# A change to a kernel

A Trainium2 kernel in raw Bass. Each change is traced through the code before it is run; then its result is given, and at the end why.

## The inputs

From the reference program:

~~~python
kernel_name = 'mk_hybrid_d2_jaxref_r8_ea5b22'
~~~

The reference program's inputs, by name, type and shape:

~~~text
L0_attn_a_hidden_states: float32 [2, 1024, 128]
L0_attn_a_attention_mask: float32 [4, 128]
L0_attn_a_rel_embeddings: float32 [64, 128]
L0_attn_a_Wq: float32 [128, 128]
L0_attn_a_bq: float32 [128]
L0_attn_a_Wk: float32 [128, 128]
L0_attn_a_bk: float32 [128]
L0_attn_a_Wv: float32 [128, 128]
L0_attn_a_bv: float32 [128]
L0_attn_a_Wo: float32 [128, 128]
L0_attn_a_bo: float32 [128]
L0_attn_a_ln_scale: float32 [128]
L0_attn_a_ln_bias: float32 [128]
L0_attn_b_Wz: float32 [128, 128]
L0_attn_b_bz: float32 [128]
L0_attn_b_Wx: float32 [128, 128]
L0_attn_b_bx: float32 [128]
L0_attn_b_WB: float32 [128, 16]
L0_attn_b_bB: float32 [16]
L0_attn_b_WC: float32 [128, 16]
L0_attn_b_bC: float32 [16]
L0_attn_b_Wdt: float32 [128, 128]
L0_attn_b_bdt: float32 [128]
L0_attn_b_A_log: float32 [128, 16]
L0_attn_b_Wout: float32 [128, 128]
L0_attn_b_bout: float32 [128]
L0_ffn_wqkv: float32 [2, 128, 1536]
L0_ffn_q_scale: float32 [2, 64]
L0_ffn_k_scale: float32 [2, 64]
L0_ffn_wo: float32 [2, 512, 128]
L0_ffn_ln_g: float32 [2, 128]
L0_ffn_ln_b: float32 [2, 128]
L0_ffn_w1: float32 [2, 128, 682]
L0_ffn_b1: float32 [2, 682]
L0_ffn_w2: float32 [2, 341, 128]
L0_ffn_b2: float32 [2, 128]
L1_attn_a_Wq: float32 [128, 256]
L1_attn_a_Wk: float32 [128, 256]
L1_attn_a_Wv: float32 [128, 256]
L1_attn_a_Wo: float32 [256, 128]
L1_attn_a_lambda_q1: float32 [16, 8]
L1_attn_a_lambda_k1: float32 [16, 8]
L1_attn_a_lambda_q2: float32 [16, 8]
L1_attn_a_lambda_k2: float32 [16, 8]
L1_attn_a_rms_scale: float32 [16]
L1_attn_b_w_qkv: float32 [6, 128, 384]
L1_attn_b_w_out: float32 [6, 128, 128]
L1_attn_b_b_out: float32 [6, 128]
L1_attn_b_gamma: float32 [6, 128]
L1_attn_b_beta: float32 [6, 128]
L1_ffn_w_gate: int32 [384, 128]
L1_ffn_w_up: int32 [384, 128]
L1_ffn_w_down: int32 [128, 384]
~~~

## The kernel

This version passes the check below. Parts that the changes do not touch are left out, as marked.

~~~python
import math
from contextlib import ExitStack, contextmanager
import numpy as np
import concourse.bass as bass
from concourse import mybir
F32 = mybir.dt.float32
BF16 = mybir.dt.bfloat16
I32 = mybir.dt.int32
ALU = mybir.AluOpType
ACT = mybir.ActivationFunctionType
AX = mybir.AxisListType
P = 128
D = 128
TOK = 2048
NT = TOK // P
NCH = TOK // 512
class Stage:
    def __init__(self, nc, tag):
        self.nc, self.tag, self.stack, self.sems = nc, tag, ExitStack(), []
    def sb(self, name, shape, dt=F32):
        return self.stack.enter_context(self.nc.sbuf_tensor(f"{self.tag}_{name}", shape, dt))
    def ps(self, name, shape, dt=F32):
        return self.stack.enter_context(self.nc.psum_tensor(f"{self.tag}_{name}", shape, dt))
    def sem(self, name):
        s = self.nc.alloc_semaphore(name=f"{self.tag}_{name}")
        self.sems.append(s)
        return s
# ... lines 28 to 31 left out
    st = Stage(nc, tag)
# ... lines 33 to 36 left out
def layer_norm(nc, st, x, out, eps, tag=""):
# ... lines 38 to 72 left out
def transpose_all(nc, st, x, xT, ident, pt, tag=""):
    turned = st.sem("turned" + tag)
    kept = st.sem("kept" + tag)
# ... lines 76 to 89 left out
HEADS = 16
HD = D // HEADS
SEQ = 1024
BATCH = TOK // SEQ
QT = SEQ // P
# ... lines 95 to 127 left out
def attn_a(nc, x, d, cst):
    G = BATCH * HEADS
# ... lines 130 to 134 left out
        ident = cst["ident"]
# ... lines 136 to 144 left out
    ident = cst["ident"]
# ... lines 146 to 148 left out
        banks = st.ps("banks", [P, 8, 512])
# ... lines 150 to 170 left out
        loaded = st.sem("loaded")
        filled = st.sem("filled")
# ... lines 173 to 177 left out
        table_mm, table_ready = st.sem("table_mm"), st.sem("table_ready")
# ... lines 179 to 343 left out
def since(eng, sem, value):
    if not isinstance(value, int) or value > 0:
        eng.wait_ge(sem, value)
def attn_a_heads(nc, cst, ctx, vh, qh, kh, tab, win):
    ident = cst["ident"]
    G = BATCH * HEADS
    NSTEP = 2 * QT
    PAIRS = QT // 2
    with stage(nc, "ah") as st:
# ... lines 353 to 360 left out
        probT = st.sb("probT", [P, 2, QT, P])
# ... lines 362 to 366 left out
        rinv = st.sb("rinv", [P, 2, QT])
        masks = st.sb("masks", [P, 2, P])
        scores = st.ps("scores", [P, 2, 2, 512])
        turned = st.ps("turned", [P, QT, P])
# ... lines 371 to 383 left out
        pv_done, out_kept, gathered = st.sem("pv_done"), st.sem("out_kept"), st.sem("gathered")
# ... lines 385 to 390 left out
        with nc.Block() as block:
# ... lines 392 to 420 left out
            def _(pe):
# ... lines 422 to 429 left out
                def base(s):
                    par, t = s // QT, s % QT
                    lo = t * P
# ... lines 433 to 453 left out
                def turn(n, s):
                    pe.wait_ge(probs_ready, n + 1)
                    since(pe, kept_a, n)
                    since(pe, kept_v, n)
                    for kt in range(QT):
                        mm = pe.transpose(turned[:, kt, :], prob[:, s % 2, kt * P:(kt + 1) * P], ident[:])
                    mm.then_inc(probs_turned, 1)
                def times_v(n, s, g):
                    if s % QT == 0:
                        pe.wait_ge(v_placed, g + 1)
                    pe.wait_ge(kept_a, n + 1)
                    pe.wait_ge(kept_v, n + 1)
                    since(pe, out_kept, n)
                    for kt in range(QT):
                        r = kt % 4 * 32
                        mm = pe.matmul(outp[r:r + VCOLS, :], v_s[:, s // QT, kt, :], probT[:, s % 2, kt, :],
                                       start=kt < 4, stop=kt >= 4, tile_position=(0, r), skip_group_check=True)
                    mm.then_inc(pv_done, 1)
# ... lines 472 to 516 left out
            def _(dve):
# ... lines 518 to 540 left out
                def run(i, first, last):
                    for s in range(NSTEP):
# ... lines 543 to 545 left out
                        lo, hi = max(t * P - 64, 0), min(t * P + 192, SEQ)
# ... lines 547 to 596 left out
def attn_a_finish(nc, x, d, cst, xn, ctx):
    ident = cst["ident"]
    with stage(nc, "af") as st:
        wo = st.sb("wo", [D, D])
# ... lines 601 to 604 left out
        banks = st.ps("banks", [P, 4, 512])
        loaded = st.sem("loaded")
        turned, kept, projected = st.sem("turned"), st.sem("kept"), st.sem("projected")
        summed, biased = st.sem("summed"), st.sem("biased")
        scaled, shifted, added = st.sem("scaled"), st.sem("shifted"), st.sem("added")
        with nc.Block() as block:
            @block.sync
            def _(sp):
                sp.dma_start(wo[:], d["L0_attn_a_Wo"]).then_inc(loaded, 16)
                for i, name in enumerate(("bo", "ln_scale", "ln_bias")):
                    src = d["L0_attn_a_" + name].rearrange("(o n) -> o n", o=1).to_broadcast([P, D])
                    sp.dma_start(rows[:, i, :], src).then_inc(loaded, 16)
            @block.tensor
            def _(pe):
                for t in range(NT):
                    b, qt = t // QT, t % QT
                    if t >= 2:
                        pe.wait_ge(kept, t - 1)
                    src = ctx[:, qt, b * HEADS:(b + 1) * HEADS, :].rearrange("p g e -> p (g e)")
                    pe.transpose(banks[:, t % 2, 0:P], src, ident[:]).then_inc(turned, 1)
                    if t == 0:
                        pe.wait_ge(loaded, 64)
                    pe.wait_ge(kept, t + 1)
                    if t >= 2:
                        pe.wait_ge(summed, t - 1)
                    pe.matmul(banks[:, 2 + t % 2, 0:D], ctxT[:, t % 2, :], wo[:], start=True, stop=True).then_inc(projected, 1)
            @block.scalar
            def _(act):
                for t in range(NT):
                    act.wait_ge(turned, t + 1)
                    if t >= 2:
                        act.wait_ge(projected, t - 1)
                    act.activation(ctxT[:, t % 2, :], banks[:, t % 2, 0:P], ACT.Copy).then_inc(kept, 1)
            @block.vector
            def _(dve):
# ... lines 640 to 642 left out
                for t in range(NT):
                    dve.wait_ge(projected, t + 1)
                    dve.wait_ge(biased, t + 1)
                    dve.tensor_tensor(y[:, t, :], banks[:, 2 + t % 2, 0:D], xn[:, t, :], ALU.add).then_inc(summed, 1)
        layer_norm(nc, st, y, z, 1e-7)
        with nc.Block() as block:
            @block.vector
            def _(dve):
                for t in range(NT):
                    dve.tensor_tensor(z[:, t, :], z[:, t, :], rows[:, 1, :], ALU.mult).then_inc(scaled, 1)
                for t in range(NT):
                    dve.wait_ge(scaled, t + 1)
                    dve.tensor_tensor(z[:, t, :], z[:, t, :], rows[:, 2, :], ALU.add).then_inc(shifted, 1)
                for t in range(NT):
                    dve.wait_ge(shifted, t + 1)
                    dve.tensor_tensor(x[:, t, :], x[:, t, :], z[:, t, :], ALU.add).then_inc(added, 1)
FF_DEPTH = 2
FF_HEADS = 8
FF_HD = 64
FF_WIN = 64
FF_INNER = FF_HEADS * FF_HD
FF_PAIRS = FF_INNER // P
HID = int(D * 4 * 2 / 3)
HID_CUT = [(0, 128), (128, 256), (256, HID)]
NEG = -1e30
def ffn_constants():
    f4 = np.float32
    half = np.arange(0, FF_HD, 2, dtype=f4)
    inv_freq = (f4(1.0) / np.power(f4(10000.0), half / f4(FF_HD))).astype(f4)
    t = np.arange(SEQ, dtype=f4)
    freqs = t[:, None] * inv_freq[None, :]
    base = ((half + f4(0.4 * FF_HD)) / f4(1.4 * FF_HD)).astype(f4)
    power = ((t - SEQ // 2) / f4(FF_WIN // 2)).astype(f4)
    scale = np.power(base[None, :], power[:, None]).astype(f4)
# ... lines 677 to 679 left out
    tabs = np.stack([two(cos * scale), signed * two(scale), two(cos / scale), signed / two(scale)]).astype(f4)
    rot = tabs.reshape(4, QT, P, FF_HD).transpose(2, 0, 1, 3)
    m, i = np.arange(P)[None, :], (np.arange(P) % FF_WIN)[:, None]
    allowed = (m <= i + FF_WIN) & (m >= i)
    first = allowed & ((m >= FF_WIN) | (np.arange(P)[:, None] >= FF_WIN))
    mask = np.where(np.stack([allowed, first], axis=1), 0.0, NEG).astype(f4)
    shift = np.zeros((P, 2, P), f4)
    shift[np.arange(P - 1), 0, np.arange(1, P)] = 1
    shift[P - 1, 1, 0] = 1
    return {"rot": np.ascontiguousarray(rot), "local_mask": mask, "shift": shift}
def ffn(nc, x, d, cst, tag):
    with stage(nc, tag) as st:
        u = st.sb("u", [P, NT, D])
        layer_norm(nc, st, x, u, 1e-5)
        with nc.Fori(0, FF_DEPTH) as layer:
            ffn_attention(nc, u, d, cst, layer, tag + "a")
            ffn_glu(nc, u, d, cst, layer, tag + "g")
        added = st.sem("added")
        with nc.Block() as block:
            @block.vector
            def _(dve):
                dve.tensor_tensor(x[:], x[:], u[:], ALU.add).then_inc(added, 1)
def row_of(ap, n):
    return ap.rearrange("(o n) -> o n", o=1).to_broadcast([n, ap.shape[0]])
def ffn_attention(nc, u, d, cst, layer, tag):
    ident, shift = cst["ident"], cst["shift"]
    PAD = FF_WIN
    with stage(nc, tag) as st:
        qT = st.sb("qT", [P, FF_PAIRS, TOK])
        kT = st.sb("kT", [P, FF_PAIRS, PAD + TOK])
        v_own = st.sb("v_own", [P, NT, FF_HEADS, FF_HD + 1])
        v_prev = st.sb("v_prev", [P, NT, FF_HEADS, FF_HD + 1])
# ... lines 712 to 877 stand in the diff
        oTp = st.ps("oTp", [P, 512])
        projp = st.ps("projp", [P, 512])
        loaded, cast = st.sem("loaded"), st.sem("cast")
        scored, max_ready, lessened, probs_ready = (st.sem(n) for n in ("scored", "max_ready", "lessened", "probs_ready"))
        probs_turned, t_kept, pv_done, inverted, o_ready = (st.sem(n) for n in ("probs_turned", "t_kept", "pv_done", "inverted", "o_ready"))
        o_turned, oT_kept, projected, added = (st.sem(n) for n in ("o_turned", "oT_kept", "projected", "added"))
        with nc.Block() as block:
            @block.sync
            def _(sp):
                sp.dma_start(wo[:], d["L0_ffn_wo"][layer].rearrange("(c p) n -> p c n", p=P)).then_inc(loaded, 16)
                sp.dma_start(mask[:], d["local_mask"]).then_inc(loaded, 16)
            @block.tensor
            def _(pe):
                def score(t):
                    if t >= 1:
# ... lines 893 to 901 stand in the diff
                                k0 = t * P + w * FF_WIN
                                mm = pe.matmul(scores[w * 64:w * 64 + 64, b, h4 * P:(h4 + 1) * P],
                                               qT[rows, pair, t * P + w * 64:t * P + w * 64 + 64],
                                               kT[rows, pair, k0:k0 + P], start=False,
                                               stop=h4 == HB - 1, skip_group_check=True)
                    mm.then_inc(scored, 1)
                def turn(t):
                    pe.wait_ge(probs_ready, t + 1)
                    if t >= 1:
                        pe.wait_ge(t_kept, t)
                    for h in range(FF_HEADS):
                        mm = pe.transpose(turned[:, h // HB, h % HB * P:(h % HB + 1) * P], prob[:, t % 2, h, :], ident[:])
# ... lines 914 to 993 stand in the diff
                        mxv = mx[:, t % 2, :].rearrange("p (b h) -> p b h", b=2)
                        dve.tensor_reduce(mxv, sv, AX.X, ALU.max).then_inc(max_ready, 1)
                        dve.wait_ge(max_ready, t + 1)
                        if t >= 2:
                            dve.wait_ge(probs_ready, t - 1)
# ... lines 999 to 1008 stand in the diff
        h = st.sb("h", [P, NT, D])
        hT = st.sb("hT", [D, TOK])
        w1 = st.sb("w1", [D, 2 * HID])
        w2 = st.sb("w2", [P, 3, D])
        b1 = st.sb("b1", [P, 6])
        b2 = st.sb("b2", [P, D])
        affine = st.sb("affine", [D, 2])
        act_g = st.sb("act_g", [P, 2, 3, 512])
        hid = st.sb("hid", [P, 2, 3, 512])
        banks = st.ps("banks", [P, 8, 512])
        loaded = st.sem("loaded")
        shifted, kept, biased = st.sem("shifted"), st.sem("kept"), st.sem("biased")
        turned, hT_ready = st.sem("turned"), st.sem("hT_ready")
        a_done, g_done, gelu_done, hid_done = (st.sem(n) for n in ("a_done", "g_done", "gelu_done", "hid_done"))
        down_done, added = st.sem("down_done"), st.sem("added")
        with nc.Block() as block:
            @block.sync
            def _(sp):
                sp.dma_start(w1[:], d["L0_ffn_w1"][layer]).then_inc(loaded, 16)
                for j, (a, b) in enumerate(HID_CUT):
                    sp.dma_start(w2[0:b - a, j, :], d["L0_ffn_w2"][layer][a:b, :]).then_inc(loaded, 16)
                    for i in range(2):
                        src = d["L0_ffn_b1"][layer][i * HID + a:i * HID + b].rearrange("(p o) -> p o", o=1)
                        sp.dma_start(b1[0:b - a, 3 * i + j:3 * i + j + 1], src).then_inc(loaded, 16)
                sp.dma_start(b2[:], d["L0_ffn_b2"][bass.ts(layer, 1), :].to_broadcast([P, D])).then_inc(loaded, 16)
# ... lines 1034 to 1037 left out
            def _(pe):
                for t in range(NT):
                    if t >= 2:
                        pe.wait_ge(kept, t - 1)
                    first = t % QT == 0
                    mm = pe.matmul(banks[:, t % 2, 0:64], shift[:, 0, :], u[:, t, 64:D], start=True, stop=first)
                    if not first:
                        mm = pe.matmul(banks[:, t % 2, 0:64], shift[:, 1, :], u[:, t - 1, 64:D], start=False, stop=True)
                    mm.then_inc(shifted, 1)
            @block.scalar
            def _(act):
                act.activation(h[:, :, 0:64], u[:, :, 0:64], ACT.Copy)
            @block.vector
            def _(dve):
                for t in range(NT):
                    dve.wait_ge(shifted, t + 1)
                    dve.tensor_copy(h[:, t, 64:D], banks[:, t % 2, 0:64]).then_inc(kept, 1)
        layer_norm(nc, st, h, h, 1e-5)
        with nc.Block() as block:
            @block.tensor
            def _(pe):
                def turn(c):
                    for j in range(4):
                        mm = pe.transpose(banks[:, 6, j * P:(j + 1) * P], h[:, 4 * c + j, :], ident[:])
                    mm.then_inc(turned, 1)
# ... lines 1063 to 1070 left out
                for c in range(NCH):
# ... lines 1072 to 1083 left out
                    if c >= 1:
                        if c >= 2:
                            pe.wait_ge(added, c - 1)
                        down(c - 1)
                pe.wait_ge(added, NCH - 1)
# ... lines 1089 to 1099 left out
            def _(dve):
                b2v = b2[:].rearrange("p (o n) -> p o n", o=1).to_broadcast([P, NT, D])
                dve.tensor_tensor(u[:], u[:], b2v, ALU.add).then_inc(biased, 1)
                def keep_h(c):
                    dve.wait_ge(turned, c + 1)
                    dve.tensor_scalar(hT[:, c * 512:(c + 1) * 512], banks[:, 6, :], affine[:, 0:1], affine[:, 1:2],
                                      ALU.mult, ALU.add).then_inc(hT_ready, 1)
                def add(c):
                    dve.wait_ge(down_done, c + 1)
                    dve.wait_ge(biased, 1)
                    y = banks[:, 7, :].rearrange("p (t n) -> p t n", t=4)
                    dve.tensor_tensor(u[:, 4 * c:4 * c + 4, :], u[:, 4 * c:4 * c + 4, :], y, ALU.add).then_inc(added, 1)
                keep_h(0)
                for c in range(NCH):
                    if c + 1 < NCH:
                        keep_h(c + 1)
                    for j, (a, b) in enumerate(HID_CUT):
# ... lines 1117 to 1120 left out
                        dve.scalar_tensor_tensor(hid[0:b - a, c % 2, j, :], banks[0:b - a, j, :], b1[0:b - a, j:j + 1],
                                                 act_g[0:b - a, c % 2, j, :], ALU.add, ALU.mult).then_inc(hid_done, 1)
# ... lines 1123 to 1125 left out
NSTATE = 16
def attn_b(nc, x, d, cst):
    ident = cst["ident"]
# ... lines 1129 to 1132 left out
        banks = st.ps("banks", [P, 8, 512])
# ... lines 1134 to 1141 left out
def attn_b_prepare(nc, d, xT, banks, z, dt, dtx):
    with stage(nc, "bp") as st:
# ... lines 1144 to 1146 left out
        loaded, projected = st.sem("loaded"), st.sem("projected")
# ... lines 1148 to 1193 left out
def attn_b_scan(nc, d, xT, banks, dt, dtx, y):
    with stage(nc, "bs") as st:
# ... lines 1196 to 1203 left out
        loaded, repeated, a_exp, a_ready = (st.sem(n) for n in ("loaded", "repeated", "a_exp", "a_ready"))
# ... lines 1205 to 1207 left out
        with nc.Block() as block:
# ... lines 1209 to 1215 left out
            def _(pe):
                pe.wait_ge(repeated, 2)
                def project(i, k, bank, sem):
                    for c in range(2):
                        tok = (k // NSTATE) * SEQ + c * 512
                        mm = pe.matmul(banks[:, bank + c, :], wrep[:, i, k % NSTATE, :], xT[:, tok:tok + 512],
                                       start=True, stop=True)
                    mm.then_inc(sem, 1)
# ... lines 1224 to 1231 left out
            def _(act):
# ... lines 1233 to 1235 left out
                for k in range(N):
# ... lines 1237 to 1239 left out
                    act.activation(decay[:, k % 2, :], dt[:, tok:tok + SEQ], ACT.Exp,
                                   scale=a[:, k % NSTATE:k % NSTATE + 1]).then_inc(decay_ready, 1)
            @block.vector
            def _(dve):
                dve.wait_ge(loaded, 80)
                for i in range(2):
                    src = wrow[:, i, :].rearrange("p (n o) -> p n o", o=1).to_broadcast([D, NSTATE, D])
# ... lines 1247 to 1249 left out
                def feed(k):
                    tok, n = (k // NSTATE) * SEQ, k % NSTATE
                    dve.wait_ge(b_done, k + 1)
                    bank = 2 * (k % 2)
# ... lines 1254 to 1264 left out
                def weigh(k):
# ... lines 1266 to 1270 left out
                    bank = 4 + 2 * (k % 2)
# ... lines 1272 to 1293 left out
        loaded, gated, biased, projected, added = (st.sem(n) for n in ("loaded", "gated", "biased", "projected", "added"))
# ... lines 1295 to 1321 left out
DF_HD = 8
DF_V = 2 * DF_HD
LAMBDA_INIT = 0.8
DF_STACK = len(Q_PARTS) * DF_HD
def diff(nc, x, d, cst):
    G = BATCH * HEADS
# ... lines 1328 to 1337 left out
    ident = cst["ident"]
    WD = HEADS * DF_V
    with stage(nc, "dp") as st:
        banks = st.ps("banks", [P, 8, 512])
# ... lines 1342 to 1352 left out
        loaded, projected, evac = st.sem("loaded"), st.sem("projected"), st.sem("evac")
# ... lines 1354 to 1432 left out
def diff_heads(nc, cst, d, ctx, vh, qh, kh, neglam):
    ident = cst["ident"]
    G = BATCH * HEADS
# ... lines 1436 to 1440 left out
        mask = st.sb("mask", [P, P])
        maskb = st.sb("maskb", [P, P], BF16)
        identb = st.sb("identb", [P, P], BF16)
        prob = st.sb("prob", [P, 2, 2, SEQ])
        both = st.sb("both", [P, 2, SEQ])
        probT = st.sb("probT", [P, 2, QT, P])
# ... lines 1447 to 1451 left out
        rinv = st.sb("rinv", [P, 2, QT, 2])
        coef = st.sb("coef", [P, 2])
        scores = st.ps("scores", [P, 2, 2, 512])
        turned = st.ps("turned", [P, QT, P])
        outp = st.ps("outp", [P, 512])
        ctxp = st.ps("ctxp", [P, QT, DF_V])
        mask_loaded, cast = st.sem("mask_loaded"), st.sem("cast")
# ... lines 1459 to 1462 left out
        inverted, coef_ready, combined = st.sem("inverted"), st.sem("coef_ready"), st.sem("combined")
        probs_turned, kept_a, kept_v = st.sem("probs_turned"), st.sem("kept_a"), st.sem("kept_v")
        v_clear, v_placed = st.sem("v_clear"), st.sem("v_placed")
        pv_done, out_kept, gathered, ctx_kept = (st.sem(n) for n in ("pv_done", "out_kept", "gathered", "ctx_kept"))
# ... lines 1467 to 1508 left out
                def turn(n, s, g):
                    t = s % QT
                    pe.wait_ge(combined, n + 1)
                    since(pe, kept_a, n)
                    since(pe, kept_v, late(g, t))
                    for kt in range(t + 1):
                        mm = pe.transpose(turned[:, kt, :], both[:, s % 2, kt * P:(kt + 1) * P], ident[:])
                    mm.then_inc(probs_turned, 1)
                def times_v(n, s, g):
                    t = s % QT
                    if t == 0:
                        pe.wait_ge(v_placed, g + 1)
                    pe.wait_ge(kept_a, n + 1)
                    since(pe, kept_v, late(g, t + 1))
                    since(pe, out_kept, n)
                    for kt in range(t + 1):
                        r = kt % 4 * 32
                        mm = pe.matmul(outp[r:r + VCOLS, 0:P], v_s[:, s // QT, kt, :], probT[:, s % 2, kt, :],
                                       start=kt < 4, stop=kt + 4 > t, tile_position=(0, r), skip_group_check=True)
                    mm.then_inc(pv_done, 1)
# ... lines 1529 to 1650 left out
def diff_finish(nc, x, d, cst, ctx):
    ident = cst["ident"]
    G = BATCH * HEADS
    with stage(nc, "dz") as st:
        sq = st.sb("sq", [P, QT, G, DF_V])
        ms = st.sb("ms", [P, QT, G])
        srow = st.sb("srow", [P, DF_V])
        wo = st.sb("wo", [P, 2, D])
        oT = st.sb("oT", [P, 2, 2, P])
        banks = st.ps("banks", [P, 4, 512])
        loaded, squared, summed, meaned, rooted, inverted, s_ready, scaled, weighted = (st.sem(n) for n in (
            "loaded", "squared", "summed", "meaned", "rooted", "inverted", "s_ready", "scaled", "weighted"))
        turned, kept, projected, added = (st.sem(n) for n in ("turned", "kept", "projected", "added"))
# ... lines 1664 to 1723 left out
    ident = cst["ident"]
# ... lines 1725 to 1731 left out
        banks = st.ps("banks", [P, 8, 512])
        layer_norm(nc, st, x, xn, 1e-5)
        transpose_all(nc, st, xn, xT, ident, banks[:, 0:2, :])
        loaded, w_ready = st.sem("loaded"), st.sem("w_ready")
        u_done, g_done, silu_done, hid_done = (st.sem(n) for n in ("u_done", "g_done", "silu_done", "hid_done"))
        down_done, added = st.sem("down_done"), st.sem("added")
# ... lines 1738 to 1781 left out
                def add(c):
                    dve.wait_ge(down_done, c + 1)
                    y = banks[:, 6 + c % 2, :].rearrange("p (t n) -> p t n", t=4)
                    dve.tensor_tensor(x[:, 4 * c:4 * c + 4, :], x[:, 4 * c:4 * c + 4, :], y, ALU.add).then_inc(added, 1)
# ... lines 1786 to 1802 left out
        added = st.sem("added")
# ... lines 1804 to 1808 left out
    ident = cst["ident"]
    with stage(nc, "ll") as st:
        h = st.sb("h", [P, NT, D])
        hT = st.sb("hT", [D, TOK])
        w = st.sb("w", [D, 3 * D])
        wo = st.sb("wo", [D, D])
# ... lines 1815 to 1823 left out
        banks = st.ps("banks", [P, 8, 512])
        layer_norm(nc, st, y, h, 1e-5)
        loaded, biased = st.sem("loaded"), st.sem("biased")
        turned, hT_ready = st.sem("turned"), st.sem("hT_ready")
# ... lines 1828 to 1830 left out
        v_done, v_kept = st.sem("v_done"), st.sem("v_kept")
        m_done, m_kept, mw_done, mw_kept, out_done, added = (st.sem(n) for n in (
            "m_done", "m_kept", "mw_done", "mw_kept", "out_done", "added"))
# ... lines 1834 to 1851 left out
                def project(b):
                    for c in range(2):
                        cs = slice(b * SEQ + c * 512, b * SEQ + (c + 1) * 512)
                        mm = pe.matmul(banks[:, c, :], w[:, 0:D], hT[:, cs], start=True, stop=True)
                    mm.then_inc(q_done, 1)
                    if b >= 1:
                        pe.wait_ge(k_less, 1)
                    for t in range(QT):
                        tok = b * SEQ + t * P
                        mm = pe.matmul(banks[:, 2 + t // 4, t % 4 * P:(t % 4 + 1) * P], hT[:, tok:tok + P], w[:, D:2 * D],
                                       start=True, stop=True)
                    mm.then_inc(k_done, 1)
                    if b >= 1:
                        pe.wait_ge(v_kept, 1)
                    for c in range(2):
                        cs = slice(b * SEQ + c * 512, b * SEQ + (c + 1) * 512)
                        mm = pe.matmul(banks[:, 4 + c, :], w[:, 2 * D:], hT[:, cs], start=True, stop=True)
                    mm.then_inc(v_done, 1)
# ... lines 1870 to 1954 left out
        ident = stack.enter_context(nc.sbuf_tensor("ident_s", [P, P], F32))
        shift = stack.enter_context(nc.sbuf_tensor("shift_s", [P, 2, P], F32))
        loaded = stack.enter_context(nc.semaphore("stream_loaded"))
        out_stored = stack.enter_context(nc.semaphore("out_stored"))
        cst = {"ident": ident, "shift": shift, "mask_c": d["mask_c"], "mask_p": d["mask_p"],
               "gather8": d["gather8"], "gather16": d["gather16"]}
# ... lines 1961 to 2012 left out
~~~

## The check

Each version is built for the chip and then run in the instruction-level simulator with its race detector on. The run must end, and the outputs must be finite and agree with the reference within bounds. A version can fail by a data race, a semaphore race, a deadlock, NaN or inf, wrong values, a read of memory that it has not written, or a refusal by the build. The simulator fills memory that was never written with NaN and refuses most reads of bytes that still belong to an earlier tile. The race detector takes semaphore waits and drains, with what follows from them, as order. Queue order serves between TensorE's matmuls and transposes, except in the row-tile case below; on another engine it does not order a compute instruction's write after an earlier compute instruction's read, whatever the distance. It also counts as data races, when nothing orders them, two engines on one PSUM bank and 32-partition quadrant, reads included; two matmuls from different row tiles of one tiling mode into one bank and quadrant; and two Pool instructions in which different Q7 cores both read or both write the same 16 partitions, the cores being counted from each operand's start partition. A wait on an engine's compute instruction covers its earlier compute instructions. Most reads of SBUF or PSUM bytes last written under another tensor's name are refused, padding included.

## Change 1, to the kernel above

~~~diff
--- before.py
+++ after.py
@@ -712,166 +712,192 @@
         ffn_qkv(nc, u, d, cst, layer, tag + "q", qT, kT, v_own, v_prev)
         ffn_windows(nc, u, d, cst, layer, tag + "w", qT, kT, v_own, v_prev)
 def ffn_qkv(nc, u, d, cst, layer, tag, qT, kT, v_own, v_prev):
-    ident, shift = cst["ident"], cst["shift"]
+    ident = cst["ident"]
+    QK = (2, FF_HEADS, FF_HD)
     with stage(nc, tag) as st:
         w = st.sb("w", [D, 3 * FF_INNER])
         srow = st.sb("srow", [P, 2, FF_HD])
-        rot = st.sb("rot", [P, 4, QT, FF_HD])
-        hT = st.sb("hT", [D, 2, FF_WIN + P])
-        sq = st.sb("sq", [P, 2, FF_HEADS, FF_HD])
-        norm = st.sb("norm", [P, 2, FF_HEADS])
-        rn = st.sb("rn", [P, 2, FF_HEADS])
-        tc = st.sb("tc", [P, 2, FF_HEADS, FF_HD])
-        ts_ = st.sb("ts", [P, 2, FF_HEADS, FF_HD])
-        banks = st.ps("banks", [P, 8, 512])
+        rot = st.sb("rot", [P, 2, 2, QT, FF_HD])
+        hT = st.sb("hT", [D, TOK])
+        sq = st.sb("sq", [P, 2, *QK])
+        norm = st.sb("norm", [P, 2, 2, FF_HEADS])
+        rn = st.sb("rn", [P, 2, 2, FF_HEADS])
+        tc = st.sb("tc", [P, 3, *QK])
+        ts_ = st.sb("ts", [P, 2, *QK])
+        qk = st.ps("qk", [P, 2, 2, 512])
+        vp = st.ps("vp", [P, 512])
+        hp = st.ps("hp", [P, 512])
+        tp = st.ps("tp", [P, 2, 512])
         loaded, table_ready = st.sem("loaded"), st.sem("table_ready")
-        shifted, h_kept, pad_zero = st.sem("shifted"), st.sem("h_kept"), st.sem("pad_zero")
-        qk_done, v_done, v_kept = st.sem("qk_done"), st.sem("v_done"), st.sem("v_kept")
+        h_turned, h_kept, filled = st.sem("h_turned"), st.sem("h_kept"), st.sem("filled")
+        qk_done, v_done, v_kept, v_moved = (st.sem(n) for n in ("qk_done", "v_done", "v_kept", "v_moved"))
         squared, summed, rooted, clipped, inverted = (st.sem(n) for n in ("squared", "summed", "rooted", "clipped", "inverted"))
-        by_cos, by_sin, rotated, scaled = st.sem("by_cos"), st.sem("by_sin"), st.sem("rotated"), st.sem("scaled")
+        products, rotated, q_scaled, k_scaled = (st.sem(n) for n in ("products", "rotated", "q_scaled", "k_scaled"))
         turned, kept = st.sem("turned"), st.sem("kept")
-        QB, KB, V0, V1, HB, TB = 0, 1, 2, 3, 4, 6
         with nc.Block() as block:
             @block.sync
             def _(sp):
                 sp.dma_start(w[:], d["L0_ffn_wqkv"][layer]).then_inc(loaded, 16)
                 sp.dma_start(srow[:, 0, :], d["L0_ffn_q_scale"][bass.ts(layer, 1), :].to_broadcast([P, FF_HD])).then_inc(loaded, 16)
                 sp.dma_start(srow[:, 1, :], d["L0_ffn_k_scale"][bass.ts(layer, 1), :].to_broadcast([P, FF_HD])).then_inc(loaded, 16)
-                sp.dma_start(rot[:], d["rot"]).then_inc(loaded, 16)
+                sp.dma_start(rot[:], d["rot"].rearrange("p (i c) t e -> p i c t e", c=2)).then_inc(loaded, 16)
+                sp.wait_ge(filled, 4)
+                for c in range(NCH):
+                    sp.wait_ge(v_kept, 4 * c + 4)
+                    lo, hi = 4 * c, 4 * c + 4
+                    end = min(hi, NT - 1)
+                    sp.dma_start(v_prev[FF_WIN:P, lo:hi], v_own[0:FF_WIN, lo:hi]).then_inc(v_moved, 16)
+                    sp.dma_start(v_prev[0:FF_WIN, lo + 1:end + 1], v_own[FF_WIN:P, lo:end]).then_inc(v_moved, 16)
+                sp.wait_ge(v_moved, 32 * NCH)
             @block.tensor
             def _(pe):
+                def turn_h(c):
+                    since(pe, h_kept, 2 * c)
+                    for j in range(4):
+                        mm = pe.transpose(hp[:, j * P:(j + 1) * P], u[:, 4 * c + j, :], ident[:])
+                    mm.then_inc(h_turned, 1)
                 def turn(t):
-                    pe.wait_ge(scaled, 2 * t + 2)
-                    if t >= 1:
-                        pe.wait_ge(kept, 2 * t)
+                    pe.wait_ge(k_scaled, t + 1)
+                    pe.wait_ge(q_scaled, t + 1)
+                    since(pe, kept, 2 * t)
                     for i in range(2):
-                        flat = tc[:, i, :, :].rearrange("p h e -> p (h e)")
+                        flat = tc[:, t % 3, i].rearrange("p h e -> p (h e)")
                         for c in range(FF_PAIRS):
-                            mm = pe.transpose(banks[:, TB + i, c * P:(c + 1) * P], flat[:, c * P:(c + 1) * P], ident[:])
+                            mm = pe.transpose(tp[:, i, c * P:(c + 1) * P], flat[:, c * P:(c + 1) * P], ident[:])
                     mm.then_inc(turned, 1)
-                pe.wait_ge(pad_zero, 4)
+                turn_h(0)
+                pe.wait_ge(loaded, 64)
+                pe.wait_ge(filled, 4)
                 for t in range(NT):
-                    if t >= 1:
-                        pe.wait_ge(h_kept, 2 * t)
-                    first = t % QT == 0
-                    pe.matmul(banks[0:64, HB, 0:P], u[:, t, 0:64], ident[:], start=True, stop=True)
-                    mm = pe.matmul(banks[64:P, HB, 0:P], u[:, t, 64:D], shift[:, 0, :], start=True, stop=first)
-                    if not first:
-                        mm = pe.matmul(banks[64:P, HB, 0:P], u[:, t - 1, 64:D], shift[:, 1, :], start=False, stop=True)
-                    mm.then_inc(shifted, 1)
-                    if t == 0:
-                        pe.wait_ge(loaded, 64)
-                    pe.wait_ge(h_kept, 2 * t + 2)
-                    own, prev = hT[:, t % 2, FF_WIN:FF_WIN + P], hT[:, t % 2, 0:P]
-                    if t >= 1:
-                        pe.wait_ge(by_sin, 2 * t)
-                        pe.wait_ge(squared, t)
-                    pe.matmul(banks[:, QB, :], own, w[:, 0:FF_INNER], start=True, stop=True)
-                    pe.matmul(banks[:, KB, :], own, w[:, FF_INNER:2 * FF_INNER], start=True, stop=True).then_inc(qk_done, 1)
-                    if t >= 1:
-                        pe.wait_ge(v_kept, 2 * t)
-                    pe.matmul(banks[:, V0, :], own, w[:, 2 * FF_INNER:], start=True, stop=True)
-                    pe.matmul(banks[:, V1, :], prev, w[:, 2 * FF_INNER:], start=True, stop=True).then_inc(v_done, 1)
-                    if t >= 1:
-                        turn(t - 1)
+                    own = hT[:, t * P:(t + 1) * P]
+                    if t % 4 == 0:
+                        pe.wait_ge(h_kept, 2 * (t // 4) + 2)
+                    since(pe, products, 3 * (t - 1))
+                    since(pe, squared, t - 1)
+                    for i in range(2):
+                        mm = pe.matmul(qk[:, t % 2, i, :], own, w[:, i * FF_INNER:(i + 1) * FF_INNER], start=True, stop=True)
+                    mm.then_inc(qk_done, 1)
+                    since(pe, v_kept, t)
+                    pe.matmul(vp[:], own, w[:, 2 * FF_INNER:], start=True, stop=True).then_inc(v_done, 1)
+                    if t % 4 == 1 and t // 4 + 1 < NCH:
+                        turn_h(t // 4 + 1)
+                    if t >= 2:
+                        turn(t - 2)
+                turn(NT - 2)
                 turn(NT - 1)
             @block.scalar
             def _(act):
                 def keep(t):
                     act.wait_ge(turned, t + 1)
-                    src = banks[:, TB, :].rearrange("p (c n) -> p c n", c=FF_PAIRS)
-                    act.activation(qT[:, :, t * P:(t + 1) * P], src, ACT.Copy).then_inc(kept, 1)
-                    src = banks[:, TB + 1, :].rearrange("p (c n) -> p c n", c=FF_PAIRS)
-                    act.activation(kT[:, :, PAD_K + t * P:PAD_K + (t + 1) * P], src, ACT.Copy).then_inc(kept, 1)
-                PAD_K = FF_WIN
-                act.wait_ge(pad_zero, 4)
-                for t in range(NT):
-                    act.wait_ge(shifted, t + 1)
+                    for i, (buf, pad) in enumerate(((qT, 0), (kT, FF_WIN))):
+                        src = tp[:, i, :].rearrange("p (c n) -> p c n", c=FF_PAIRS)
+                        act.activation(buf[:, :, pad + t * P:pad + (t + 1) * P], src, ACT.Copy).then_inc(kept, 1)
+                def keep_h(c):
+                    act.wait_ge(h_turned, c + 1)
+                    act.activation(hT[0:64, c * 512:(c + 1) * 512], hp[0:64, :], ACT.Copy).then_inc(h_kept, 1)
+                    n = 512 if (c + 1) * 512 % SEQ else 511
+                    act.activation(hT[64:P, c * 512 + 1:c * 512 + 1 + n], hp[64:P, 0:n], ACT.Copy).then_inc(h_kept, 1)
+                act.wait_ge(filled, 4)
+                keep_h(0)
+                for t in range(NT + 2):
+                    if 1 <= t <= NT:
+                        act.wait_ge(summed, t)
+                        act.activation(norm[:, (t - 1) % 2], norm[:, (t - 1) % 2], ACT.Sqrt).then_inc(rooted, 1)
+                    if t < NT:
+                        act.wait_ge(qk_done, t + 1)
+                        since(act, summed, t - 1)
+                        act.activation(sq[:, t % 2].rearrange("p i h e -> p i (h e)"), qk[:, t % 2], ACT.Square).then_inc(squared, 1)
+                        act.wait_ge(v_done, t + 1)
+                        act.activation(v_own[:, t, :, 0:FF_HD], vp[:].rearrange("p (h e) -> p h e", h=FF_HEADS),
+                                       ACT.Copy).then_inc(v_kept, 1)
+                        if t % 4 == 1 and t // 4 + 1 < NCH:
+                            keep_h(t // 4 + 1)
                     if t >= 2:
-                        act.wait_ge(v_done, t - 1)
-                    if t >= 1:
-                        act.wait_ge(h_kept, 2 * t)
-                        act.activation(hT[:, t % 2, 0:FF_WIN], hT[:, (t - 1) % 2, P:P + FF_WIN], ACT.Copy).then_inc(h_kept, 1)
-                    else:
-                        act.activation(hT[:, 0, 0:FF_WIN], ident[:, 0:FF_WIN], ACT.Copy, scale=0.0).then_inc(h_kept, 1)
-                    act.activation(hT[:, t % 2, FF_WIN:FF_WIN + P], banks[:, HB, 0:P], ACT.Copy).then_inc(h_kept, 1)
-                    act.wait_ge(qk_done, t + 1)
-                    if t >= 1:
-                        act.wait_ge(summed, t)
-                    act.activation(sq[:].rearrange("p i h e -> p i (h e)"), banks[:, QB:QB + 2, :], ACT.Square).then_inc(squared, 1)
-                    act.wait_ge(summed, t + 1)
-                    act.activation(norm[:], norm[:], ACT.Sqrt).then_inc(rooted, 1)
-                    act.wait_ge(v_done, t + 1)
-                    for bank, buf in ((V0, v_own), (V1, v_prev)):
-                        src = banks[:, bank, :].rearrange("p (h e) -> p h e", h=FF_HEADS)
-                        act.activation(buf[:, t, :, 0:FF_HD], src, ACT.Copy).then_inc(v_kept, 1)
-                    if t >= 1:
-                        keep(t - 1)
-                keep(NT - 1)
+                        keep(t - 2)
             @block.vector
             def _(dve):
                 dve.wait_ge(loaded, 64)
                 half = FF_HD // 2
                 for i in range(2):
                     cosrow = srow[:, i, :].rearrange("p (o e) -> p o e", o=1).to_broadcast([P, QT, FF_HD])
-                    dve.tensor_tensor(rot[:, 2 * i, :, :], rot[:, 2 * i, :, :], cosrow, ALU.mult).then_inc(table_ready, 1)
+                    dve.tensor_tensor(rot[:, i, 0], rot[:, i, 0], cosrow, ALU.mult).then_inc(table_ready, 1)
                     for a, b in ((0, half), (half, 0)):
                         sinrow = srow[:, i, b:b + half].rearrange("p (o e) -> p o e", o=1).to_broadcast([P, QT, half])
-                        dve.tensor_tensor(rot[:, 2 * i + 1, :, a:a + half], rot[:, 2 * i + 1, :, a:a + half], sinrow,
+                        dve.tensor_tensor(rot[:, i, 1, :, a:a + half], rot[:, i, 1, :, a:a + half], sinrow,
                                           ALU.mult).then_inc(table_ready, 1)
                 dve.wait_ge(table_ready, 6)
-                for t in range(NT):
-                    dve.wait_ge(squared, t + 1)
+                def times_cos(t):
+                    dve.wait_ge(qk_done, t + 1)
+                    since(dve, turned, t - 2)
+                    src = qk[:, t % 2].rearrange("p i (h e) -> p i h e", e=FF_HD)
+                    cosb = rot[:, :, 0, t % QT, :].rearrange("p i (o e) -> p i o e", o=1).to_broadcast([P, *QK])
+                    dve.tensor_tensor(tc[:, t % 3], src, cosb, ALU.mult).then_inc(products, 1)
+                def times_sin(t):
+                    since(dve, rotated, 2 * (t - 1))
+                    src = qk[:, t % 2].rearrange("p i (h e) -> p i h e", e=FF_HD)
+                    for a, b in ((0, half), (half, 0)):
+                        sinb = rot[:, :, 1, t % QT, a:a + half].rearrange("p i (o e) -> p i o e", o=1)
+                        dve.tensor_tensor(ts_[:, t % 2, :, :, a:a + half], src[:, :, :, b:b + half],
+                                          sinb.to_broadcast([P, 2, FF_HEADS, half]), ALU.mult).then_inc(products, 1)
+                def clip(t):
+                    dve.wait_ge(rooted, t + 1)
+                    since(dve, q_scaled, t - 1)
+                    since(dve, k_scaled, t - 1)
+                    dve.tensor_scalar(rn[:, t % 2], norm[:, t % 2], 1e-12, None, ALU.max).then_inc(clipped, 1)
+                for t in range(NT + 1):
+                    if t < NT:
+                        times_cos(t)
+                    if t >= 1:
+                        clip(t - 1)
+                    if t < NT:
+                        times_sin(t)
                     if t >= 1:
                         dve.wait_ge(clipped, t)
-                    dve.tensor_reduce(norm[:], sq[:], AX.X, ALU.add).then_inc(summed, 1)
+                        dve.reciprocal(rn[:, (t - 1) % 2], rn[:, (t - 1) % 2]).then_inc(inverted, 1)
+                    if t < NT:
+                        dve.wait_ge(squared, t + 1)
+                        since(dve, clipped, t - 1)
+                        dve.tensor_reduce(norm[:, t % 2], sq[:, t % 2], AX.X, ALU.add).then_inc(summed, 1)
                     if t >= 1:
-                        dve.wait_ge(turned, t)
-                    for i in range(2):
-                        src = banks[:, QB + i, :].rearrange("p (h e) -> p h e", h=FF_HEADS)
-                        cosb = rot[:, 2 * i, t % QT, :].rearrange("p (o e) -> p o e", o=1).to_broadcast([P, FF_HEADS, FF_HD])
-                        dve.tensor_tensor(tc[:, i, :, :], src, cosb, ALU.mult).then_inc(by_cos, 1)
-                        for a, b in ((0, half), (half, 0)):
-                            sinb = rot[:, 2 * i + 1, t % QT, a:a + half].rearrange("p (o e) -> p o e", o=1)
-                            mm = dve.tensor_tensor(ts_[:, i, :, a:a + half], src[:, :, b:b + half],
-                                                   sinb.to_broadcast([P, FF_HEADS, half]), ALU.mult)
-                            if a == 0:
-                                mm.then_inc(by_cos, 1)
-                        mm.then_inc(by_sin, 1)
-                    dve.wait_ge(rooted, t + 1)
-                    dve.tensor_scalar(rn[:], norm[:], 1e-12, None, ALU.max).then_inc(clipped, 1)
-                    dve.wait_ge(clipped, t + 1)
-                    dve.reciprocal(rn[:], rn[:]).then_inc(inverted, 1)
-                    dve.wait_ge(inverted, t + 1)
-                    for i in range(2):
-                        dve.wait_ge(by_sin, 2 * t + i + 1)
-                        dve.wait_ge(by_cos, 4 * t + 2 * i + 2)
-                        dve.tensor_tensor(tc[:, i, :, :], tc[:, i, :, :], ts_[:, i, :, :], ALU.add).then_inc(rotated, 1)
-                    for i in range(2):
-                        dve.wait_ge(rotated, 2 * t + i + 1)
-                        rnb = rn[:, i, :].rearrange("p (h o) -> p h o", o=1).to_broadcast([P, FF_HEADS, FF_HD])
-                        dve.tensor_tensor(tc[:, i, :, :], tc[:, i, :, :], rnb, ALU.mult).then_inc(scaled, 1)
+                        r = t - 1
+                        dve.wait_ge(inverted, r + 1)
+                        dve.wait_ge(rotated, 2 * r + 1)
+                        rnb = rn[:, r % 2, 1, :].rearrange("p (h o) -> p h o", o=1).to_broadcast([P, FF_HEADS, FF_HD])
+                        dve.tensor_tensor(tc[:, r % 3, 1], tc[:, r % 3, 1], rnb, ALU.mult).then_inc(k_scaled, 1)
             @block.gpsimd
             def _(pool):
-                pool.memset(kT[:, :, 0:FF_WIN], 0.0).then_inc(pad_zero, 1)
-                pool.memset(v_own[:, :, :, FF_HD:FF_HD + 1], 1.0).then_inc(pad_zero, 1)
-                pool.memset(v_prev[:, :, :, FF_HD:FF_HD + 1], 1.0).then_inc(pad_zero, 1)
-                pool.memset(sq[:], 0.0).then_inc(pad_zero, 1)
+                pool.memset(kT[:, :, 0:FF_WIN], 0.0).then_inc(filled, 1)
+                pool.memset(v_own[:, :, :, FF_HD:FF_HD + 1], 1.0).then_inc(filled, 1)
+                pool.wait_ge(filled, 2)
+                pool.memset(v_prev[0:FF_WIN, 0], 0.0).then_inc(filled, 1)
+                pool.wait_ge(filled, 3)
+                pool.memset(hT[64:P, :].rearrange("p (b n) -> p b n", n=SEQ)[:, :, 0:1], 0.0).then_inc(filled, 1)
+                for t in range(NT + 1):
+                    if t < NT:
+                        pool.wait_ge(products, 3 * t + 3)
+                        for i in (1, 0):
+                            pool.tensor_tensor(tc[:, t % 3, i], tc[:, t % 3, i], ts_[:, t % 2, i], ALU.add).then_inc(rotated, 1)
+                    if t >= 1:
+                        r = t - 1
+                        pool.wait_ge(rotated, 2 * r + 2)
+                        pool.wait_ge(inverted, r + 1)
+                        rnb = rn[:, r % 2, 0, :].rearrange("p (h o) -> p h o", o=1).to_broadcast([P, FF_HEADS, FF_HD])
+                        pool.tensor_tensor(tc[:, r % 3, 0], tc[:, r % 3, 0], rnb, ALU.mult).then_inc(q_scaled, 1)
 def ffn_windows(nc, u, d, cst, layer, tag, qT, kT, v_own, v_prev):
     ident = cst["ident"]
     HB = FF_HEADS // 2
     with stage(nc, tag) as st:
         wo = st.sb("wo", [P, FF_PAIRS, D])
         mask = st.sb("mask", [P, 2, P])
-        maskb = st.sb("maskb", [P, 2, P], BF16)
+        maskb = st.sb("maskb", [P, 2, HB, P], BF16)
         identb = st.sb("identb", [P, P], BF16)
         mx = st.sb("mx", [P, 2, FF_HEADS])
         less = st.sb("less", [P, 2, FF_HEADS, P])
         prob = st.sb("prob", [P, 2, FF_HEADS, P])
-        probT = st.sb("probT", [P, FF_HEADS, P])
-        rinv = st.sb("rinv", [P, FF_HEADS])
-        o = st.sb("o", [P, FF_HEADS, FF_HD])
-        oT = st.sb("oT", [P, FF_PAIRS, P])
+        probT = st.sb("probT", [P, 2, FF_HEADS, P])
+        rinv = st.sb("rinv", [P, 2, FF_HEADS])
+        o = st.sb("o", [P, 2, FF_HEADS, FF_HD])
+        oT = st.sb("oT", [P, 2, FF_PAIRS, P])
         scores = st.ps("scores", [P, 2, 512])
         turned = st.ps("turned", [P, 2, 512])
         outp = st.ps("outp", [P, 2, 512])
@@ -893,9 +919,8 @@
                         pe.wait_ge(lessened, 2 * t)
                     which = 1 if t % QT == 0 else 0
                     for b in range(2):
-                        for h4 in range(HB):
-                            pe.matmul(scores[:, b, h4 * P:(h4 + 1) * P], identb[:], maskb[:, which, :],
-                                      start=h4 == 0, stop=False, skip_group_check=True)
+                        pe.matmul(scores[:, b, :], identb[:], maskb[:, which].rearrange("p h n -> p (h n)"),
+                                  start=True, stop=False, skip_group_check=True)
                         for h4 in range(HB):
                             rows, pair = slice(b * 64, b * 64 + 64), h4
                             for w in range(2):
@@ -914,80 +939,78 @@
                     mm.then_inc(probs_turned, 1)
                 def times_v(t):
                     pe.wait_ge(t_kept, t + 1)
-                    if t >= 1:
-                        pe.wait_ge(o_ready, 2 * t)
+                    since(pe, o_ready, 2 * t)
                     for h in range(FF_HEADS):
                         slot = h % 2 * HB + h // 2
                         for w, v in ((0, v_prev), (1, v_own)):
                             mm = pe.matmul(outp[w * 64:w * 64 + 64, h // HB, h % HB * 65:h % HB * 65 + 65],
-                                           probT[:, slot, w * 64:w * 64 + 64], v[:, t, h, :], start=True, stop=True)
+                                           probT[:, t % 2, slot, w * 64:w * 64 + 64], v[:, t, h, :], start=True, stop=True)
                     mm.then_inc(pv_done, 1)
-                def project(t):
+                def turn_o(t):
                     pe.wait_ge(o_ready, 2 * t + 2)
-                    if t >= 1:
-                        pe.wait_ge(oT_kept, t)
-                    of = o[:].rearrange("p h e -> p (h e)")
+                    since(pe, oT_kept, t)
+                    of = o[:, t % 2].rearrange("p h e -> p (h e)")
                     for c in range(FF_PAIRS):
                         mm = pe.transpose(oTp[:, c * P:(c + 1) * P], of[:, c * P:(c + 1) * P], ident[:])
                     mm.then_inc(o_turned, 1)
+                def project(t):
                     pe.wait_ge(oT_kept, t + 1)
-                    if t >= 1:
-                        pe.wait_ge(added, t)
+                    since(pe, added, t)
                     for c in range(FF_PAIRS):
-                        mm = pe.matmul(projp[:, 0:D], oT[:, c, :], wo[:, c, :], start=c == 0, stop=c == FF_PAIRS - 1)
+                        mm = pe.matmul(projp[:, 0:D], oT[:, t % 2, c, :], wo[:, c, :], start=c == 0, stop=c == FF_PAIRS - 1)
                     mm.then_inc(projected, 1)
                 pe.wait_ge(cast, 2)
                 pe.wait_ge(loaded, 32)
-                for t in range(NT + 2):
+                for t in range(NT + 4):
                     if t < NT:
                         score(t)
-                    if 2 <= t:
-                        project(t - 2)
+                    if 2 <= t < NT + 2:
+                        times_v(t - 2)
                     if 1 <= t <= NT:
                         turn(t - 1)
-                        times_v(t - 1)
+                    if 3 <= t < NT + 3:
+                        turn_o(t - 3)
+                    if 4 <= t:
+                        project(t - 4)
             @block.scalar
             def _(act):
                 def keep(t):
                     act.wait_ge(probs_turned, t + 1)
-                    if t >= 1:
-                        act.wait_ge(pv_done, t)
-                    act.activation(probT[:], turned[:].rearrange("p b (h n) -> p (b h) n", h=HB), ACT.Copy).then_inc(t_kept, 1)
+                    since(act, pv_done, t - 1)
+                    act.activation(probT[:, t % 2], turned[:].rearrange("p b (h n) -> p (b h) n", h=HB), ACT.Copy).then_inc(t_kept, 1)
                 def keep_o(t):
                     act.wait_ge(o_turned, t + 1)
-                    if t >= 1:
-                        act.wait_ge(projected, t)
-                    act.activation(oT[:].rearrange("p c n -> p (c n)"), oTp[:], ACT.Copy).then_inc(oT_kept, 1)
-                for t in range(NT + 2):
+                    since(act, projected, t - 1)
+                    act.activation(oT[:, t % 2].rearrange("p c n -> p (c n)"), oTp[:], ACT.Copy).then_inc(oT_kept, 1)
+                for t in range(NT + 3):
                     if t < NT:
                         act.wait_ge(lessened, 2 * t + 2)
                         if t >= 2:
                             act.wait_ge(probs_turned, t - 1)
                         act.activation(prob[:, t % 2, :, :], less[:, t % 2, :, :], ACT.Exp, scale=8.0).then_inc(probs_ready, 1)
-                    if 2 <= t:
-                        keep_o(t - 2)
                     if 1 <= t <= NT:
                         keep(t - 1)
+                    if 3 <= t:
+                        keep_o(t - 3)
             @block.vector
             def _(dve):
                 dve.wait_ge(loaded, 32)
-                dve.tensor_copy(maskb[:], mask[:]).then_inc(cast, 1)
+                dve.tensor_copy(maskb[:], mask[:].rearrange("p k (o n) -> p k o n", o=1).to_broadcast([P, 2, HB, P])).then_inc(cast, 1)
                 dve.tensor_copy(identb[:], ident[:]).then_inc(cast, 1)
                 def normalise(t):
                     dve.wait_ge(pv_done, t + 1)
                     sums = outp[:, :, 0:HB * 65].rearrange("p b (h e) -> p b h e", e=65)
-                    if t >= 1:
-                        dve.wait_ge(o_ready, 2 * t)
-                        dve.wait_ge(o_turned, t)
-                    dve.reciprocal(rinv[:].rearrange("p (b h o) -> p b h o", b=2, o=1), sums[:, :, :, 64:65]).then_inc(inverted, 1)
+                    since(dve, o_ready, 2 * (t - 1))
+                    since(dve, o_turned, t - 1)
+                    dve.reciprocal(rinv[:, t % 2].rearrange("p (b h o) -> p b h o", b=2, o=1), sums[:, :, :, 64:65]).then_inc(inverted, 1)
                     dve.wait_ge(inverted, t + 1)
                     for b in range(2):
-                        rb = rinv[:, b * HB:(b + 1) * HB].rearrange("p (h o) -> p h o", o=1).to_broadcast([P, HB, FF_HD])
-                        dve.tensor_tensor(o[:, b * HB:(b + 1) * HB, :], sums[:, b, :, 0:FF_HD], rb, ALU.mult).then_inc(o_ready, 1)
+                        rb = rinv[:, t % 2, b * HB:(b + 1) * HB].rearrange("p (h o) -> p h o", o=1).to_broadcast([P, HB, FF_HD])
+                        dve.tensor_tensor(o[:, t % 2, b * HB:(b + 1) * HB, :], sums[:, b, :, 0:FF_HD], rb, ALU.mult).then_inc(o_ready, 1)
                 def add(t):
                     dve.wait_ge(projected, t + 1)
                     dve.tensor_tensor(u[:, t, :], u[:, t, :], projp[:, 0:D], ALU.add).then_inc(added, 1)
-                for t in range(NT + 2):
+                for t in range(NT + 4):
                     if t < NT:
                         dve.wait_ge(scored, t + 1)
                         sv = scores[:].rearrange("p b (h n) -> p b h n", h=HB)
@@ -999,10 +1022,10 @@
                         for b in range(2):
                             mb = mx[:, t % 2, b * HB:(b + 1) * HB].rearrange("p (h o) -> p h o", o=1).to_broadcast([P, HB, P])
                             dve.tensor_tensor(less[:, t % 2, b * HB:(b + 1) * HB, :], sv[:, b], mb, ALU.subtract).then_inc(lessened, 1)
-                    if 2 <= t:
-                        add(t - 2)
-                    if 1 <= t <= NT:
-                        normalise(t - 1)
+                    if 2 <= t < NT + 2:
+                        normalise(t - 2)
+                    if 4 <= t:
+                        add(t - 4)
 def ffn_glu(nc, u, d, cst, layer, tag):
     ident, shift = cst["ident"], cst["shift"]
     with stage(nc, tag) as st:
~~~

### Trace

1. Hunks in order.
- `ffn_qkv`: `hT` becomes [D, TOK]; `sq`, `norm`, `rn`, `ts` get 2 slots, `tc` 3; PSUM becomes `qk` (4 banks), `vp`, `hp` (1 each), `tp` (2). `v_prev` is filled by DMA from `v_own`. Pool takes the rotation adds and the q scaling. New semaphores: `h_turned`, `filled`, `v_moved`, `products`, `q_scaled`, `k_scaled`.
- `ffn_windows` buffers: `maskb` gains HB; `probT`, `rinv`, `o`, `oT` get 2 slots.
- `score`: one mask matmul per bank.
- `times_v`, `turn_o`, `project`, `keep`, `keep_o`, `normalise`: slots `t % 2`, changed waits, deeper loops.
- DVE loop: `normalise(t - 2)`, `add(t - 4)`.

2. Space. PSUM in `ffn_qkv`: 4+1+1+2 = 8 banks. SBUF per partition: `qT` 32768, `kT` 33792, `v_own` and `v_prev` 33280 each, `u` 8192, `x` 8192 if [P, NT, D], `ident` and `shift` 1536: 151040. The stage adds `w` 6144, `srow` 512, `rot` 8192, `hT` 8192, `sq` 8192, `tc` 12288, `ts` 8192, `norm` and `rn` 256: 51968. Total 203008 against about 212992 usable. Other top-level allocations are left out; the printed ones fit.

3. The Pool memsets and `filled`. Increments 1 and 2 come from full-partition memsets. `pool.wait_ge(filled, 2)` precedes the third, `pool.wait_ge(filled, 3)` the fourth, so values 2, 3, 4 each have one meaning. The memset on `hT[64:P]` starts at partition 64 and follows a wait covering all three earlier ones. The next Pool instruction waits on `products` 3, after DVE, PE and `pe.wait_ge(filled, 4)`. The offset memset is fenced on both sides.

4. Is all of `hT` written? c=0: rows 64+ get columns 1..512; c=1: n=511, columns 513..1023; c=2: 1025..1536; c=3: 1537..2047. Columns 0 and 1024 come from the memset. Tile t=4 reads 512..639 after `h_kept` ≥ 4; tile 3 reads 384..511. `keep_h(1)` writes 512..1023 in rows 0:64, not touched by tiles 0..3. `turn_h(c)` waits `h_kept` 2c before reusing `hp`. Coverage is whole and the one-token shift matches the old `shift` matmuls.

5. `v_prev` DMAs. c=0: upper half tiles 0..3 from `v_own[0:64, 0:4]`, lower half tiles 1..4 from `v_own[64:128, 0:4]`. c=3: end=15, lower tiles 13..15 from 12..14. Tile 0 lower half is the memset, ones column zero, but upper half supplies 1 for the unmasked keys. `v_kept` ≥ 4c+4 orders the reads; the final wait is 128 = 8×16. Values match the old `prev` window.

6. Who reads bank pair `qk[:, t % 2]`? PE writes it and increments `qk_done`. ScalarE: `act.wait_ge(qk_done, t + 1)`, `since(act, summed, t - 1)`, then Square reading `qk[:, t % 2]` on all 128 partitions. VectorE `times_cos(t)`: `dve.wait_ge(qk_done, t + 1)`, `since(dve, turned, t - 2)`, then `tensor_tensor(tc[:, t % 3], src, cosb, ...)` with `src = qk[:, t % 2]`.
The old loop opened with `dve.wait_ge(squared, t + 1)` before its reads of the banks. In the new loop that wait stands after `times_cos(t)` and `times_sin(t)`, just before the reduce.

7. Run t=0. ACT: `filled` 4, `keep_h(0)`, `qk_done` 1, `since(summed, -1)` skipped, Square on banks of slot 0. DVE: `table_ready` 6, `qk_done` 1, `since(turned, -2)` skipped, `times_cos(0)`, then `since(rotated, -2)` skipped, two `times_sin(0)` reads. Does anything place Square(0) before or after these? ACT has waited on no DVE semaphore so far: its waits are `filled`, `h_turned`, `qk_done`. PE before the qk matmuls waited on `loaded`, `filled`, `h_kept` only. DVE has waited on `loaded`, `table_ready`, `qk_done`; `qk_done` 1 carries `h_kept` 2, which covers ACT only up to `keep_h(0)`, before Square(0). Both engines are released by the same increment and read the same two banks in all four quadrants. The Trainium skill, "PSUM — Partial Sum Buffer", states that two different engines on one bank and quadrant collide, a ScalarE read with a VectorE read included, and the check counts it as a data race. The pair is unordered on every schedule.

8. Does a middle trip differ? t=5: ACT waits `summed` ≥ 5 (reduce of tile 4, in DVE trip 4) before Sqrt and Square(5); `times_cos(5)` comes later on DVE and is not covered. DVE before `times_cos(5)` has waited `squared` 5 (Square(4)) and `turned` 3, which needs `k_scaled` 3 and `kept` 4, both earlier than Square(5). The same conflict recurs, and again at t=15.

9. Remaining `ffn_qkv` reuse. PE overwrite of `qk` slot at t: `products` ≥ 3(t−1) covers tiles 0..t−2, `squared` ≥ t−1 covers Square(t−2). `vp`: `v_kept` ≥ t. `tc` slot: `turned` ≥ t−2 covers turn(t−3). `ts` slot: `rotated` ≥ 2(t−1) covers the adds of t−2. `rn` slot: `q_scaled`, `k_scaled` ≥ t−1. `norm`: `clipped` ≥ t−1. Pool order i=(1,0) makes `rotated` 2r+1 the k add, which the DVE scaling waits for. These are closed by the quoted counts.

10. Deadlock in `ffn_qkv`? ACT trip t waits `summed` t, given by DVE trip t−1 after `squared` t, already issued. DVE `clip(t-1)` needs `rooted` t, issued at the head of ACT trip t. PE `turn(t-2)` needs `q_scaled` t−1, from Pool trip t−1, which needs `products` 3t and `inverted` t−1 from DVE trip t−1. `keep(t-2)` follows in ACT trip t. Every wait points backwards.

11. `ffn_windows`. The mask matmul writes 512 fp32 columns, one bank, `start=True`, the rest accumulate. `probT` slot: `pv_done` ≥ t−1. `turned`: `t_kept` ≥ t. `outp`: `o_ready` ≥ 2t, from `normalise(t-1)` in DVE trip t+1, before `times_v(t)` in PE trip t+2. `o` slot: `o_turned` ≥ t−1 is turn_o(t−2) in PE trip t+1, which needs `normalise(t-2)` from DVE trip t. `oT`: `projected` ≥ t−1; `keep_o(t)` in trip t+3 needs project(t−2) in PE trip t+2. `projp`: `added` ≥ t. Each PSUM tensor here has a single reading engine, and the waits run backwards.

12. Weighing. The printed space sums fit, so a refusal is not indicated, although unseen allocations leave the margin unproven. The memsets, `hT` and the DMAs close. The first fault expected is the unordered ScalarE Square and VectorE `times_cos(0)` on the banks of `qk[:, 0]`, at the first tile of the first layer; it is independent of schedule. The run should stop there with a PSUM bank conflict reported as a data race.

Verdict before the run: it fails with a data race (chance of passing: 4 in 100).

### Result

The version failed with a data race.

~~~text
PsumBankConflict: PSUM bank conflict (core 0): Activation READ(ffn0aq_qk) and the earlier DVE READ(ffn0aq_qk) both use PSUM bank 0, partitions 0-31, and nothing orders them: the earlier instruction is DVE instruction #1850 and engine Activation is only synchronized with DVE instructions through #1841.
Prior Instruction I-4531 : DVE TensorTensor out=[dt.float32@ffn0aq_ts_set+32:[[2048, 128], [64, 16], [1, 32]]] in=[dt.float32@ffn0aq_qk_set:[[2048, 128], [64, 16], [1, 32]], dt.float32@ffn0aq_rot_set+544:[[2048, 128], [1024, 2], [0, 8], [1, 32]]] op=AluOpType.mult  update:S[ffn0aq_products]++1
Current Instruction I-4352 : ACT Activation wait:S[ffn0aq_qk_done]>=1 out=[dt.float32@ffn0aq_sq_set:[[2048, 128], [1, 1024]]] in=[dt.float32@ffn0aq_qk_set:[[2048, 128], [1, 1024]], 0, 1, 0] func=ActivationFunctionType.Square  update:S[ffn0aq_squared]++1
~~~

## Trying a fix

Step 7 found it: `Activation READ(ffn0aq_qk)` is Square(0), released by `qk_done` 1, and DVE #1850 is a `times_sin(0)` product on bank 0. Activation is synchronized with DVE only through #1841. `times_cos` must wait for `squared`, as the old loop did.

~~~diff
--- before.py
+++ after.py
@@ -828,5 +828,5 @@
                 dve.wait_ge(table_ready, 6)
                 def times_cos(t):
-                    dve.wait_ge(qk_done, t + 1)
+                    dve.wait_ge(squared, t + 1)
                     since(dve, turned, t - 2)
                     src = qk[:, t % 2].rearrange("p i (h e) -> p i h e", e=FF_HD)
~~~

`squared` t+1 follows Square(t), which itself waited for `qk_done` t+1, so all three products of a tile come after both the matmuls and the Square. PE still waits for `products` and `squared` before reusing a slot. Square(t) needs only `summed` t from DVE trip t-1, so no cycle appears. No space or count changes. The remaining risk is a second fault hidden in left-out lines or in the rewritten windows. Chance of passing: 86 in 100.

The patched version passed the check.

The pass confirms that the wait on `squared` closes the reported conflict and that no second fault shows in the check; the patched version was not run on a chip. It is a cure. It gives up the overlap of Square(t) with tile t's products, and leaves the later `squared` wait redundant. The "must" before the patch is too strong: the rule asks only for an order, and placing Square(t) after the three products of tile t would be one too.

## Why change 1 failed

The rule is the check's: two engines on one PSUM bank and quadrant need an order between them, reads included. The Trainium skill, "PSUM — Partial Sum Buffer", has the same rule; by that page a chip would raise `PSUM_COLLISION` and give colliding readers mostly wrong data whenever the reads overlap in time. In the passing kernel `dve.wait_ge(squared, t + 1)` at the head of the VectorE loop protected the bank reads.

The trace in hindsight. The forecast before the first run was right, and steps 6 and 7 decided it. The instruction reported is the second `times_sin(0)` product, not `times_cos(0)` as step 12 expected; the cause is the same. Step 2 left the unprinted allocations open; the build accepted the space.

To carry over. When a pipelining change moves a wait or replaces it with the producer's semaphore, list every engine that reads or writes each PSUM bank and check that any two engines' accesses to one bank and quadrant are ordered against each other; two reads count as well, and it is not enough that both come after the matmul.
